# A change to a kernel

A Trainium2 kernel in raw Bass. Each change is traced through the code before it is run; then its result is given, and at the end why.

## The inputs

From the reference program:

~~~python
kernel_name = 'mk_sandwich_d1_jaxref_r8_2dea79'
~~~

The reference program's inputs, by name, type and shape:

~~~text
L0_attn_x: float32 [8, 256, 128]
L0_attn_Wk: float32 [128, 128]
L0_attn_bk: float32 [128]
L0_attn_Wq: float32 [128, 128]
L0_attn_bq: float32 [128]
L0_attn_Wv: float32 [128, 128]
L0_attn_bv: float32 [128]
L0_attn_Wlr: float32 [128, 1]
L0_attn_blr: float32 [1]
L0_attn_W1: float32 [128, 128]
L0_attn_b1: float32 [128]
L0_attn_W2: float32 [128, 128]
L0_attn_b2: float32 [128]
L0_ffn_ln_g: float32 [128]
L0_ffn_ln_b: float32 [128]
L0_ffn_rW: float32 [128, 8]
L0_ffn_rb: float32 [8]
L0_ffn_W1: float32 [8, 128, 256]
L0_ffn_b1: float32 [8, 256]
L0_ffn_W2: float32 [8, 256, 128]
L0_ffn_b2: float32 [8, 128]
~~~

## The kernel

This version passes the check below. Parts that the changes do not touch are left out, as marked.

~~~python
from contextlib import ExitStack
import concourse.bass as bass
from concourse import mybir
ALU = mybir.AluOpType
ACT = mybir.ActivationFunctionType
AX_X = mybir.AxisListType.X
F32 = mybir.dt.float32
F32R = mybir.dt.float32r
P = 128
BLOCK = 512
LN_EPS = 1e-5
LR = 0.01
# ... lines 13 to 15 left out
def widths(D, E, HF):
    packs = []
    for names in ((("Wk", D), ("Wv", D), ("W1", D), ("Wlr", D), ("blr", 1), ("vectors", 7 + E * HF // D)),
                  (("W2", D), ("W2T", D), ("Wq", D), ("rW", E), ("rb", E), ("b2", D))):
        pack, first = {}, 0
        for name, width in names:
            pack[name] = (first, width)
            first += width
        packs.append((pack, first))
    return packs
def memory_and_experts(nc, x, early, late, fW1, fW2, out):
    B, S, D = x.shape
    E, H, HF = fW1.shape
    N = B * S
    T = N // P
    NB = N // BLOCK
    TB = BLOCK // P
    C = HF // P
    assert D == P and H == P and T == NB * TB
    UB = E * C
    STEPS = NB * E
# ... lines 37 to 40 left out
    with ExitStack() as ctx:
        def sb(name, shape, dt=F32):
            return ctx.enter_context(nc.sbuf_tensor(name, shape, dt))
        def sem(name):
            return ctx.enter_context(nc.semaphore(name))
        bank = [ctx.enter_context(nc.psum_tensor(f"bank{i}", [P, BLOCK], F32)) for i in range(8)]
        x_tok = sb("x_tok", [P, T, D])
        xn_tok = sb("xn_tok", [P, T, D])
        x1_tok = xn_tok
# ... lines 50 to 59 left out
        k_tok = sb("k_tok", [P, T, D])
        h1_tok = sb("h1_tok", [P, T, D])
# ... lines 62 to 70 left out
        zT = alrT
        zt_tok = h1_tok
        z_hi = sb("z_hi", [P, N], F32R)
# ... lines 74 to 77 left out
        fW2_sb = sb("fW2_sb", [P, E * C * H])
        TE = TB * E
        w_parts = sb("w_parts", [P, NB, 4 * TE], F32R)
        wT = sb("wT", [P, NB * P], F32R)
        b2_raw = sb("b2_raw", [P, BLOCK])
        b2_diag = sb("b2_diag", [P, BLOCK], F32R)
        def buffers(*tensors):
            return [tensor[:, i * BLOCK:(i + 1) * BLOCK] for tensor in tensors for i in range(NB)]
        g_buf = buffers(sig1, h1T, k_tok[:].rearrange("p t d -> p (t d)"))
        G_RING = len(g_buf)
        y_tok = xnT[:].rearrange("p (t d) -> p t d", d=D)
# ... lines 89 to 92 left out
        def part(pack, at, name):
            first, width = at[name]
            return pack[:, first:first + width]
        wk_sb, wv_sb, w1_sb, wlr_b, blr_b, cols = (part(early_sb, early_at, n) for n in early_at)
        w2_sb, w2T_sb, wq_sb, rw_sb, rb_b, _ = (part(late_sb, late_at, n) for n in late_at)
        BK, BQ, BV, B1, B2, G, BB, FB1 = range(8)
# ... lines 99 to 101 left out
        gb = sb("gb", [P, 2, NB])
        gbs = sb("gbs", [P, 2])
        gb_tmp = sb("gb_tmp", [P, 2])
        bn = sb("bn", [P, 2])
        bn_half = sb("bn_half", [P, 1])
        stats = sb("stats", [P, T, 6])
        LX, LR_, L1, LZ, LY = range(5)
        mv = sb("mv", [P, 5, T, 2])
# ... lines 110 to 115 stand in the diff
        lg = sb("lg", [P, T, E + SORTED - TOP_K])
        ranked = sb("ranked", [P, T, SORTED])
        chosen = sb("chosen", [P, T, SORTED])
        marked = sb("marked", [P, T, E + SORTED - TOP_K])
        gate = sb("gate", [P, T, E])
        picked = sb("picked", [P, T, E])
        pair_sum = sb("pair_sum", [P, T])
        w_tok = sb("w_tok", [P, T, E])
        x_in = [sem(f"x_in{i}") for i in range(NB)]
        early_in, late_in, fw1_in, fw2_in = (sem(n) for n in ("early_in", "late_in", "fw1_in", "fw2_in"))
        out_done = sem("out_done")
        zeroed, ident_ready, half_ready, table_ready, rest_ready = (sem(n) for n in (
            "zeroed", "ident_ready", "half_ready", "table_ready", "rest_ready"))
        b2_zeroed, b2_in, b2_high, b2_ready, fw_hi_done, fw_lo_done = (sem(n) for n in (
            "b2_zeroed", "b2_in", "b2_high", "b2_ready", "fw_hi_done", "fw_lo_done"))
        dve_step = sem("dve_step")
        vpe_ready = [sem(f"vpe_ready{i}") for i in range(5)]
        rstd_ready = [sem(f"rstd_ready{i}") for i in range(5)]
        xn_ready, k_mm, kT_ready, v_mm, z1_mm, sig1_ready, nsig1_ready = (sem(n) for n in (
            "xn_ready", "k_mm", "kT_ready", "v_mm", "z1_mm", "sig1_ready", "nsig1_ready"))
        s1_done, h1_done, hv_done, alr_mm, alr_ready, z2_mm, sig2_ready, nsig2_ready, s2_done = (sem(n) for n in (
            "s1_done", "h1_done", "hv_done", "alr_mm", "alr_ready", "z2_mm", "sig2_ready", "nsig2_ready", "s2_done"))
        e_done, m2_done, dz2_done, dh1_mm, dh1_done, m1_done, dz1_done = (
            sem(n) for n in ("e_done", "m2_done", "dz2_done", "dh1_mm", "dh1_done", "m1_done", "dz1_done"))
        tr_mm, tr_out, q_mm, qT_ready, gw2_mm, gw1_mm, w2n_ready, w1n_ready, bn_ready = (
            sem(n) for n in ("tr_mm", "tr_out", "q_mm", "qT_ready", "gw2_mm", "gw1_mm",
                             "w2n_ready", "w1n_ready", "bn_ready"))
        rz1_mm, rs1_ready, rh1_done, rz2_mm, rs2_ready, r_done, r_tr = (sem(n) for n in (
            "rz1_mm", "rs1_ready", "rh1_done", "rz2_mm", "rs2_ready", "r_done", "r_tr"))
        x1_ready, zt_ready, zt_tr, zT_ready, zhi_done, zlo_done = (
            sem(n) for n in ("x1_ready", "zt_ready", "zt_tr",
                             "zT_ready", "zhi_done", "zlo_done"))
        lg_mm, gate_in, gate_ready, w_ready, w_high, w_low, w_tr, wT_ready = (sem(n) for n in (
            "lg_mm", "gate_in", "gate_ready", "w_ready", "w_high", "w_low", "w_tr", "wT_ready"))
        shift_ready, centred, lg_read, dp_done = (sem(n) for n in (
# ... lines 151 to 158 stand in the diff
        def wave(w):
            if w == NB:
                last = NB - 1
                yield from (("dh1", last), ("dz2", last), ("q", 0), ("gw2", last), ("dz1", last), ("q", 1),
                            ("gw1", last), ("q", 2), ("q", 3))
                return
            for what in WAVE:
                b = w + LAG[what]
                if 0 <= b < NB:
                    yield what, b
        TURNS = [("x", 0), ("x", 1), ("x", 2)]
        for w in range(NB + 1):
            TURNS += [step for step in wave(w) if step[0] in ("x", "k", "h1", "dz2", "dz1")]
        PARTS = [(TB * b, TB) for b in range(NB - 1)] + [(T - TB, TB // 2), (T - TB // 2, TB // 2)]
        def part_tiles(q):
            return slice(PARTS[q][0], sum(PARTS[q]))
        def turn(kind, b):
            return TURNS.index((kind, b))
# ... lines 177 to 184 stand in the diff
        CENTRE = 4
        def due(position, slot):
# ... lines 187 to 193 stand in the diff
            return range(RETRIEVED[p][0], sum(RETRIEVED[p]))
        def piece_span(p):
            return slice(RETRIEVED[p][0], sum(RETRIEVED[p]))
        def piece(tensor, p):
            return tensor[:, RETRIEVED[p][0] * P:sum(RETRIEVED[p]) * P]
        def piece_width(p):
            return RETRIEVED[p][1] * P
        def tiles(b):
            return range(TB * b, TB * b + TB)
        def cut(tensor, b):
            return tensor[:, b * BLOCK:(b + 1) * BLOCK]
        def tok(tensor, b):
            return tensor[:, TB * b:TB * b + TB, :]
        def col(i):
            return cols[:, i:i + 1]
# ... lines 209 to 212 left out
        def _(sp):
# ... lines 214 to 227 left out
            for first in range(0, P, E):
                t = first // E % TB
                sp.dma_start(b2_raw[first:first + E, t * H:(t + 1) * H],
                             late[0:E, b2_first:b2_first + b2_width]).then_inc(b2_in, 16)
            for q in range(len(PARTS)):
                sp.wait_ge(yn_done, q + 1)
                sp.dma_start(out_v[:, part_tiles(q), :], x1_tok[:, part_tiles(q), :]).then_inc(out_done, 16)
            sp.wait_ge(out_done, 16 * len(PARTS))
        @block.gpsimd
        def _(pool):
# ... lines 238 to 243 left out
            def rsqrt(ln, b, where=None):
                where = where or slice(TB * b, TB * b + TB)
                pool.wait_ge(vpe_ready[ln], b + 1)
                pool.tensor_tensor(rstd[:, ln, where], vpe[:, ln, where],
                                   minus_half[:, 0:where.stop - where.start],
                                   ALU.pow).then_inc(rstd_ready[ln], 1)
            rsqrt(LX, 0)
            rsqrt(LX, 1)
            rsqrt(LX, 2)
            rsqrt(LX, 3)
# ... lines 254 to 266 stand in the diff
            piece_rsqrt(LR_, 1)
            piece_rsqrt(LZ, 0)
# ... lines 269 to 274 stand in the diff
                    piece_rsqrt(LR_, b + 1)
                b = due(RESIDUAL, slot)
                if b:
                    piece_rsqrt(LZ, b + 1)
                    piece_rsqrt(L1, b + 1)
                b = due(Y_STATS, slot - E)
                if b:
                    rsqrt(LY, b - 1)
            for q in (NB - 1, NB):
                rsqrt(LY, q, part_tiles(q))
        @block.tensor
        def _(pe):
            def mm(out_, lhsT, rhs, start=True, stop=True):
                return pe.matmul(out_, lhsT, rhs, start=start, stop=stop)
            def transposed(kind, b, pieces):
# ... lines 290 to 292 left out
                for i in range(TB):
                    last = pe.transpose(bank[7][:, i * P:(i + 1) * P], pieces(i), ident[:])
                last.then_inc(tr_mm, 1)
            def feature_major_x(b):
                pe.wait_ge(xn_ready, b + 1)
                transposed("x", b, lambda i: xn_tok[:, TB * b + i, :])
# ... lines 299 to 308 left out
            def q_product(b):
                pe.wait_ge(late_in, 16)
                if b == 0:
                    pe.wait_ge(alr_ready, NB)
                if b == 1:
                    pe.wait_ge(hv_done, NB)
                if b >= len(Q_BANK):
                    pe.wait_ge(qT_ready, b - len(Q_BANK) + 1)
# ... lines 317 to 321 left out
            def alr_product(b):
                pe.wait_ge(kT_ready, min(b + 2, NB))
# ... lines 324 to 345 left out
            def gradient(into, left, right, b, kind, done):
                pe.wait_ge(tr_out, turn(kind, b) + 1)
                for t in tiles(b):
                    last = mm(into, left[:, t, :], right[:, t, :], start=(t == 0), stop=(t == T - 1))
                if b == NB - 1:
                    last.then_inc(done, 1)
            def keep_clock(scratch, count):
                for _ in range(count):
                    pe.transpose(bank[scratch][:, 0:P], ident[:], ident[:])
            pe.wait_ge(ident_ready, 1)
            keep_clock(6, WARM_UP)
# ... lines 357 to 374 left out
            for w in range(NB + 1):
                for what, b in wave(w):
                    if what in steps:
                        steps[what](b)
# ... lines 379 to 385 stand in the diff
                    pe.wait_ge(rs2_ready, 1)
                ins = mm(bank[RZ1[p]][:, where], w1n[:], piece(qT, p)[:, where])
                if last:
                    ins.then_inc(rz1_mm, 1)
            def rz1_product(p):
# ... lines 391 to 397 stand in the diff
                if p == 4:
                    pe.wait_ge(lg_read, 2)
                pe.wait_ge(rh1_done, p + 1)
# ... lines 401 to 409 stand in the diff
                mm(bank[RZ2[p]][:], w2n[:], piece(r_s1, p), start=False, stop=True).then_inc(rz2_mm, 1)
            def token_major_hidden(p):
                pe.wait_ge(rh1_done, p + 1)
                for i, t in enumerate(piece_tiles(p)):
                    mm(bank[R_BANK[p]][:, i * P:(i + 1) * P], r_h1T[:, t * P:(t + 1) * P], ident[:],
                       start=(i == 0), stop=False)
            def token_major_rest(p):
                pe.wait_ge(rs2_ready, p + 1)
                for i, t in enumerate(piece_tiles(p)):
                    last = mm(bank[R_BANK[p]][:, i * P:(i + 1) * P], r_s2[:, t * P:(t + 1) * P], ident[:],
                              start=False, stop=(i == HALF - 1))
                last.then_inc(r_tr, 1)
            def r_transpose(p):
                pe.wait_ge(r_done, p - 1)
                pe.wait_ge(lg_read, p - 1)
                if p == 3:
                    pe.wait_ge(tanh_ready, 1)
                for i, t in enumerate(piece_tiles(p)):
                    last = pe.transpose(bank[R_BANK[p]][:, i * P:(i + 1) * P], rT[:, t * P:(t + 1) * P], ident[:])
# ... lines 429 to 434 stand in the diff
                    pe.wait_ge(zT_ready, p)
                    pe.wait_ge(wT_ready, p - 1)
                for i, t in enumerate(piece_tiles(p)):
                    last = pe.transpose(bank[Z_BANK[p]][:, i * P:(i + 1) * P], zt_tok[:, t, :], ident[:])
                last.then_inc(zt_tr, 1)
            def logits(b):
                pe.wait_ge(zT_ready, b + 2)
                pe.wait_ge(x1_ready, b + 2)
                for i, t in enumerate(tiles(b)):
                    last = mm(bank[4][:, i * E:(i + 1) * E], zT[:, t * P:(t + 1) * P], rw_sb)
                last.then_inc(lg_mm, 1)
            def w_transpose(b):
                pe.wait_ge(w_low, b + 1)
                pe.wait_ge(zT_ready, b + 2)
                pe.transpose(bank[7][:, 0:P], w_parts[:, b, :].bitcast(F32), ident[:]).then_inc(w_tr, 1)
            def b2_term(b):
                if b == 0:
                    pe.wait_ge(b2_ready, 1)
                    pe.wait_ge(rs2_ready, 3)
                else:
# ... lines 455 to 461 stand in the diff
            rz2_product(0)
            token_major_hidden(0)
            rz2_product(1)
            token_major_rest(0)
            token_major_hidden(1)
# ... lines 467 to 477 stand in the diff
                mm(into, w_lo, a_hi, start=False, stop=False)
                return mm(into, w_hi, a_lo, start=False, stop=stop)
            def hidden(n):
                j, i = divmod(n, UB)
                s = slice(i * P, (i + 1) * P)
                if i == 0:
                    pe.wait_ge(zhi_done, j + 2)
                    pe.wait_ge(zlo_done, j + 2)
                if n >= len(H_BANK):
                    pe.wait_ge(g_done, n - len(H_BANK) + 1)
                product3(bank[H_BANK[n % len(H_BANK)]][:], fW1_hi[:, s], fW1_lo[:, s], cut(z_hi, j), cut(z_lo, j),
                         True, True).then_inc(h_mm, 1)
            def first_hidden():
                halves = [slice(h * HALF * P, (h + 1) * HALF * P) for h in range(2)]
                pe.wait_ge(x1_ready, 2)
                for h, where in enumerate(halves):
                    pe.wait_ge(zhi_done, h + 1)
                    for n in range(len(H_BANK)):
                        if h == 0 and n == 2:
                            pe.wait_ge(rs1_ready, 4)
# ... lines 498 to 504 stand in the diff
                        last = mm(bank[H_BANK[n]][:, where], fW1_hi[:, n * P:(n + 1) * P], z_lo[:, where],
                                  start=False, stop=(h == 1))
# ... lines 507 to 526 stand in the diff
                    first_hidden()
                    logits(0)
                elif slot + AHEAD < STEPS:
                    for n in range(C * (slot + AHEAD), C * (slot + AHEAD) + C):
                        if n >= len(H_BANK):
                            hidden(n)
                if slot == 0:
                    pe.wait_ge(fw2_in, 16)
                    pe.wait_ge(rs2_ready, 4)
                    pe.wait_ge(zT_ready, 2)
                if slot == 1:
# ... lines 538 to 545 stand in the diff
                    rz2_product(len(RETRIEVED) - 1)
                if due(R_TR, slot):
                    r_transpose(due(R_TR, slot) + 1)
                if due(Z_TR, slot):
                    z_transpose(due(Z_TR, slot) + 1)
# ... lines 551 to 555 left out
        def _(act):
            def copy(dst, src, s, **kw):
                act.activation(dst, src, ACT.Identity, **kw).then_inc(s, 1)
            def sigmoid(b, product, source, into, bias, s):
                act.wait_ge(product, b + 1)
                act.activation(cut(into, b), source[:], ACT.Sigmoid, bias=bias).then_inc(s, 1)
            def one_less(b, sig, into, ready, read, s):
# ... lines 563 to 566 left out
                act.activation(into[:, slot * BLOCK:(slot + 1) * BLOCK], cut(sig, b), ACT.Identity,
                               scale=-1.0, bias=1.0).then_inc(s, 1)
            def transposed(kind, b, into):
                n = turn(kind, b)
                act.wait_ge(tr_mm, n + 1)
                act.activation(into, bank3(7), ACT.Identity).then_inc(tr_out, 1)
            def xnT_out(b):
                transposed("x", b, cut(xnT, b).rearrange("p (t d) -> p t d", d=P))
            def kT_out(b):
                act.wait_ge(k_mm, b + 1)
                copy(cut(kT, b), bank[1][:], kT_ready, bias=col(BK))
            def sig1_out(b):
                sigmoid(b, z1_mm, bank[3], sig1, col(B1), sig1_ready)
            def nsig1_out(b):
                one_less(b, sig1, nsig1, sig1_ready, dz1_done, nsig1_ready)
            def sig2_out(b):
                sigmoid(b, z2_mm, bank[5], sig2, col(B2), sig2_ready)
            def nsig2_out(b):
                one_less(b, sig2, nsig2, sig2_ready, dz2_done, nsig2_ready)
            def fw1_high(piece):
                if piece == 0:
                    act.wait_ge(fw1_in, 16)
                s = slice(piece * E * HF // PIECES, (piece + 1) * E * HF // PIECES)
                copy(fW1_hi[:, s], fW_raw[:, s], fw_hi_done)
            def qT_out(b):
                act.wait_ge(q_mm, b + 1)
                copy(cut(qT, b), bank[Q_BANK[b % len(Q_BANK)]][:], qT_ready, bias=col(BQ))
# ... lines 594 to 614 left out
            for w in range(NB + 1):
                for what, b in wave(w):
                    if (what, b) == ("k", NB - 1):
# ... lines 618 to 620 left out
            def silu1(p):
                act.wait_ge(rz1_mm, p + 1)
                if p == 0:
                    act.wait_ge(bn_ready, 1)
                    act.wait_ge(dz1_done, NB)
                act.activation(piece(r_s1, p), bank[RZ1[p]][:, 0:piece_width(p)], ACT.Silu,
                               bias=bn[:, 0:1]).then_inc(rs1_ready, 1)
            def silu2(p):
# ... lines 629 to 634 stand in the diff
                copy(piece(z_hi, p), source, zhi_done, scale=col(G), bias=col(BB))
                copy(piece(zT, p), source, zT_ready, scale=col(G), bias=col(BB))
            def gate_tanh(b):
                act.wait_ge(gate_in, b + 1)
                act.activation(tok(gate, b), tok(gate, b), ACT.Tanh).then_inc(gate_ready, 1)
            def wT_out(b):
                act.wait_ge(w_tr, b + 1)
                copy(wT[:, b * P:(b + 1) * P], bank[7][:, 0:P], wT_ready)
            def last_silu():
# ... lines 644 to 646 left out
                act.activation(nsig1[:, 0:BLOCK], bank[RZ2[p]][:], ACT.Identity, scale=0.5,
                               bias=bn_half[:]).then_inc(halved, 1)
                act.activation(nsig2[:, 0:BLOCK], bank[RZ2[p]][:], ACT.Tanh, scale=0.5,
                               bias=bn_half[:]).then_inc(tanh_ready, 1)
            silu1(0)
            silu1(1)
            silu2(0)
            silu2(1)
            silu1(2)
# ... lines 656 to 664 stand in the diff
                    act.wait_ge(y_mm, (n - G_RING) // C + 1)
                act.activation(g_buf[n % G_RING], bank[H_BANK[n % len(H_BANK)]][:], ACT.Gelu,
                               bias=col(FB1 + n % UB)).then_inc(g_done, 1)
            def centre_residual(b):
                act.wait_ge(init_done, b + 1)
                act.wait_ge(shift_ready, b + 2)
                for t in tiles(b):
                    last = act.activation(x1_tok[:, t, :], x1_tok[:, t, :], ACT.Identity, bias=neg_shift[:, t:t + 1])
                last.then_inc(centred, 1)
            for slot in range(-AHEAD, STEPS):
                if slot + AHEAD < STEPS:
                    for c in range(C):
                        gelu(C * (slot + AHEAD) + c)
# ... lines 678 to 684 left out
                    centre_residual(slot // E)
                if due(Z_TR, slot):
                    zT_out(due(Z_TR, slot) + 1)
                if due(GATE, slot):
# ... lines 689 to 694 stand in the diff
            def step(ins):
                ins.then_inc(dve_step, 1)
                steps[0] += 1
                return steps[0]
# ... lines 699 to 702 left out
            def run(*pieces):
                pieces = list(pieces)
                while pieces:
                    pieces = [p for p in pieces if next(p, "end") != "end"]
            def span(b):
                return slice(TB * b, TB * b + TB)
            def statistics(ln, where, source):
                for i, t in enumerate(where):
                    last = dve.bn_stats(stats[:, t, :], source(i, t))
                yield from link(last)
                for t in where:
                    last = dve.bn_aggr(mv[:, ln, t, :], stats[:, t, :])
                yield from link(last)
            def plus_eps(ln, where):
                dve.tensor_scalar(vpe[:, ln, where], mv[:, ln, where, 1], LN_EPS, None,
                                  ALU.add).then_inc(vpe_ready[ln], 1)
            def normalise(ln, where, into, source, scale):
                for t in where:
                    last = dve.tensor_scalar(into[:, t, :], source[:, t, :], mv[:, ln, t, 0:1],
                                             scale[:, t:t + 1], ALU.subtract, ALU.mult)
                return last
            def x_stats(b):
                dve.wait_ge(x_in[b], 16)
                run(statistics(LX, tiles(b), lambda i, t: x_tok[:, t, :]))
                plus_eps(LX, span(b))
            def x_norm(b):
                dve.wait_ge(rstd_ready[LX], b + 1)
                normalise(LX, tiles(b), xn_tok, x_tok, rstd[:, LX, :]).then_inc(xn_ready, 1)
            def layer1(b):
                dve.wait_ge(sig1_ready, b + 1)
                dve.scalar_tensor_tensor(out=cut(s1, b), in0=bank[3][:], scalar=col(B1),
                                         in1=cut(sig1, b), op0=ALU.add, op1=ALU.mult).then_inc(s1_done, 1)
                dve.wait_ge(s1_done, b + 1)
                dve.tensor_tensor(cut(h1T, b), cut(s1, b), cut(kT, b), ALU.add).then_inc(h1_done, 1)
# ... lines 737 to 739 left out
            def layer1_slope(b):
                dve.wait_ge(nsig1_ready, b + 1)
                dve.scalar_tensor_tensor(out=ring(nsig1, b), in0=cut(s1, b), scalar=1.0, in1=ring(nsig1, b),
                                         op0=ALU.subtract, op1=ALU.mult).then_inc(m1_done, 1)
            def target(b):
                dve.wait_ge(v_mm, b + 1)
                dve.wait_ge(h1_done, b + 1)
                dve.scalar_tensor_tensor(out=cut(hvT, b), in0=bank[2][:], scalar=col(BV), in1=cut(h1T, b),
                                         op0=ALU.add, op1=ALU.subtract).then_inc(hv_done, 1)
            def layer2(b):
                dve.wait_ge(sig2_ready, b + 1)
                dve.scalar_tensor_tensor(out=cut(s2, b), in0=bank[5][:], scalar=col(B2),
                                         in1=cut(sig2, b), op0=ALU.add, op1=ALU.mult).then_inc(s2_done, 1)
                dve.wait_ge(s2_done, b + 1)
                dve.wait_ge(hv_done, b + 1)
                dve.tensor_tensor(cut(eT, b), cut(hvT, b), cut(s2, b), ALU.subtract).then_inc(e_done, 1)
                dve.wait_ge(nsig2_ready, b + 1)
                dve.scalar_tensor_tensor(out=ring(nsig2, b), in0=cut(s2, b), scalar=1.0, in1=ring(nsig2, b),
                                         op0=ALU.subtract, op1=ALU.mult).then_inc(m2_done, 1)
                dve.wait_ge(e_done, b + 1)
                dve.wait_ge(alr_ready, b + 1)
                dve.scalar_tensor_tensor(out=cut(dpT, b), in0=cut(eT, b), scalar=-GRAD_SCALE,
                                         in1=cut(alrT, b), op0=ALU.mult, op1=ALU.mult).then_inc(dp_done, 1)
                dve.wait_ge(dp_done, b + 1)
                dve.wait_ge(m2_done, b + 1)
                dve.scalar_tensor_tensor(out=cut(dz2T, b), in0=ring(nsig2, b), scalar=1.0, in1=cut(dpT, b),
                                         op0=ALU.add, op1=ALU.mult,
                                         accum_out=gb[:, 1, b:b + 1]).then_inc(dz2_done, 1)
            def fw1_low(piece):
                dve.wait_ge(fw_hi_done, piece + 1)
                s = slice(piece * E * HF // PIECES, (piece + 1) * E * HF // PIECES)
                dve.tensor_tensor(fW1_lo[:, s], fW_raw[:, s], fW1_hi[:, s].bitcast(F32),
                                  ALU.subtract).then_inc(fw_lo_done, 1)
            def layer1_back(b):
                dve.wait_ge(dh1_mm, b + 1)
                dve.tensor_tensor(cut(dh1T, b), bank[6][:], cut(dpT, b), ALU.add).then_inc(dh1_done, 1)
                dve.wait_ge(dh1_done, b + 1)
                dve.wait_ge(m1_done, b + 1)
                dve.scalar_tensor_tensor(out=cut(dz1T, b), in0=ring(nsig1, b), scalar=1.0, in1=cut(dh1T, b),
                                         op0=ALU.add, op1=ALU.mult,
                                         accum_out=gb[:, 0, b:b + 1]).then_inc(dz1_done, 1)
            def adam(new, old, g, tmp, rcp, ready):
                yield from link(dve.tensor_scalar(tmp, g, -1.0, ADAM_EPS, ALU.mult, ALU.add))
                yield from link(dve.scalar_tensor_tensor(out=tmp, in0=g, scalar=ADAM_EPS, in1=tmp, op0=ALU.add,
                                              op1=ALU.max))
                yield from link(dve.reciprocal(rcp, tmp))
                yield from link(dve.scalar_tensor_tensor(out=tmp, in0=g, scalar=-LR, in1=rcp, op0=ALU.mult, op1=ALU.mult))
                last = dve.scalar_tensor_tensor(out=new, in0=old, scalar=1.0 - LR * WD, in1=tmp,
                                                op0=ALU.mult, op1=ALU.add)
# ... lines 789 to 797 left out
            for w in range(NB + 1):
                if w < NB:
# ... lines 800 to 802 left out
                else:
                    x_norm(NB - 1)
                if w < NB:
                    target(w)
                    layer1_slope(w)
                if w < NB - 1:
                    fw1_low(w)
                if w < NB:
                    layer2(w)
            fw1_low(NB - 1)
            dve.wait_ge(late_in, 16)
            dve.wait_ge(gw2_mm, 1)
            dve.wait_ge(dz1_done, NB)
# ... lines 816 to 828 stand in the diff
                dve.tensor_tensor(piece(r_h1T, p), piece(r_s1, p), piece(qT, p), ALU.add).then_inc(rh1_done, 1)
            def retrieved_sum(p):
                if p == len(RETRIEVED) - 1:
                    dve.wait_ge(last_s2_done, 1)
                else:
                    dve.wait_ge(rs2_ready, p + 1)
                dve.wait_ge(rh1_done, p + 1)
                dve.tensor_tensor(piece(rT, p), piece(r_s2, p), piece(r_h1T, p), ALU.add).then_inc(r_done, 1)
            def half_of_bias():
                dve.tensor_scalar(bn_half[:], bn[:, 1:2], 0.5, None, ALU.mult).then_inc(half_bias, 1)
            def last_product():
                dve.wait_ge(halved, 1)
                dve.wait_ge(tanh_ready, 1)
                dve.scalar_tensor_tensor(out=piece(r_s2, len(RETRIEVED) - 1), in0=nsig2[:, 0:BLOCK], scalar=1.0,
                                         in1=nsig1[:, 0:BLOCK], op0=ALU.add, op1=ALU.mult).then_inc(last_s2_done, 1)
# ... lines 844 to 847 left out
            def residual(p):
                where = piece_span(p)
                dve.wait_ge(rstd_ready[LR_], p + 1)
                for i, t in enumerate(piece_tiles(p)):
                    last = dve.scalar_tensor_tensor(out=x1_tok[:, t, :], in0=bank[R_BANK[p]][:, i * P:(i + 1) * P],
                                                    scalar=rstd[:, LR_, t:t + 1], in1=x_tok[:, t, :],
                                                    op0=ALU.mult, op1=ALU.add)
# ... lines 855 to 857 left out
                yield from statistics(L1, piece_tiles(p), lambda i, t: x1_tok[:, t, :])
                dve.tensor_scalar(vpe[:, LZ, where], mv[:, L1, where, 1], 1.0 + LN_EPS, LN_EPS * LN_EPS,
                                  ALU.mult, ALU.add).then_inc(vpe_ready[LZ], 1)
            def residual_rest(p):
                where = piece_span(p)
                plus_eps(L1, where)
                dve.scalar_tensor_tensor(out=neg_shift[:, where], in0=mv[:, LR_, where, 0], scalar=-1.0,
                                         in1=rstd[:, LR_, where], op0=ALU.mult,
                                         op1=ALU.mult).then_inc(shift_ready, 1)
# ... lines 867 to 872 stand in the diff
                                  ALU.subtract).then_inc(zlo_done, 1)
            def choose(b):
                if b == 0:
                    dve.wait_ge(rest_ready, 2)
                dve.wait_ge(lg_mm, b + 1)
                dve.tensor_tensor(lg[:, span(b), 0:E], bank[4][:, 0:TB * E].rearrange("p (t e) -> p t e", e=E),
                                  rb_b.unsqueeze(1).to_broadcast([P, TB, E]), ALU.add).then_inc(lg_read, 1)
# ... lines 880 to 884 left out
                copied = step(dve.tensor_scalar(chosen[:, span(b), 0:TOP_K], ranked[:, span(b), 0:TOP_K], 1.0, None,
                                                ALU.mult))
                yield from link(dve.tensor_tensor(pair_sum[:, span(b)], ranked[:, span(b), 0],
                                                  ranked[:, span(b), 1], ALU.add))
                dve.scalar_tensor_tensor(out=tok(gate, b),
                                         in0=pair_sum[:, span(b)].unsqueeze(2).to_broadcast([P, TB, E]),
                                         scalar=-0.5, in1=lg[:, span(b), 0:E], op0=ALU.mult,
                                         op1=ALU.add).then_inc(gate_in, 1)
# ... lines 893 to 898 left out
                yield from link(dve.tensor_scalar(tok(picked, b), tok(picked, b), 0.5, None, ALU.mult))
            def route(b):
                dve.wait_ge(gate_ready, b + 1)
                dve.scalar_tensor_tensor(out=tok(w_tok, b), in0=tok(gate, b), scalar=1.0, in1=tok(picked, b),
                                         op0=ALU.add, op1=ALU.mult).then_inc(w_ready, 1)
                yield
                dve.wait_ge(w_ready, b + 1)
                weight = tok(w_tok, b).rearrange("p t e -> p (t e)").unsqueeze(1).to_broadcast([P, 2, TE])
                parts = w_parts[:, b, :].rearrange("p (i k c) -> p i k c", i=2, c=TE)
                dve.tensor_scalar(parts[:, :, 0, :], weight, 1.0, None, ALU.mult).then_inc(w_high, 1)
                yield
                dve.wait_ge(w_high, b + 1)
                dve.tensor_tensor(parts[:, :, 1, :], weight, parts[:, :, 0, :].bitcast(F32),
                                  ALU.subtract).then_inc(w_low, 1)
            def start_sum(j):
                dve.wait_ge(b2_mm, j + 1)
                dve.wait_ge(rstd_ready[L1], j + 2)
                for i, t in enumerate(tiles(j)):
                    last = dve.scalar_tensor_tensor(out=y_tok[:, t, :], in0=x1_tok[:, t, :],
                                                    scalar=rstd[:, L1, t:t + 1],
                                                    in1=bank[B2_BANK][:, i * P:(i + 1) * P],
                                                    op0=ALU.mult, op1=ALU.add)
                last.then_inc(init_done, 1)
            def add_expert(m):
                j, e = divmod(m, E)
                dve.wait_ge(y_mm, m + 1)
                if e:
                    dve.wait_ge(acc_done, m)
                else:
                    dve.wait_ge(w_ready, j + 1)
                    dve.wait_ge(init_done, j + 1)
                for i, t in enumerate(tiles(j)):
                    last = dve.scalar_tensor_tensor(out=y_tok[:, t, :],
                                                    in0=bank[Y_BANK[m % len(Y_BANK)]][:, i * P:(i + 1) * P],
# ... lines 933 to 953 stand in the diff
                dve.wait_ge(centred, where.start // TB + 1)
                for t in range(where.start, where.stop):
                    last = dve.tensor_scalar(y_tok[:, t, :], y_tok[:, t, :], mv[:, LY, t, 0:1],
                                             rstd[:, LY, t:t + 1], ALU.subtract, ALU.mult)
                yield from link(last)
                dve.tensor_tensor(x1_tok[:, where, :], x1_tok[:, where, :], y_tok[:, where, :],
                                  ALU.add).then_inc(yn_done, 1)
            hidden_sum(0)
            hidden_sum(1)
            run(norm_r(0))
            run(norm_r(1))
            run(residual(0))
# ... lines 966 to 982 stand in the diff
                    hidden_sum(3)
                    hidden_sum(4)
                if due(R_SUM, slot):
                    p = due(R_SUM, slot) + 1
# ... lines 987 to 991 left out
                if due(NORM_R, slot):
                    run(norm_r(due(NORM_R, slot) + 1))
                if due(RESIDUAL, slot):
                    run(residual(due(RESIDUAL, slot) + 1))
# ... lines 996 to 998 left out
                if due(Y_STATS, slot - E):
                    run(y_stats(due(Y_STATS, slot - E) - 1))
                if due(Z_LOW, slot):
                    z_low(due(Z_LOW, slot) + 1)
                if due(Y_NORM, slot - E):
                    run(y_norm(due(Y_NORM, slot - E) - 1))
                if due(CHOOSE, slot):
# ... lines 1006 to 1017 stand in the diff
    import concourse.bacc as _bacc
    from concourse import mybir as _mybir
    from concourse.bass_utils import run_bass_kernel_spmd as _run
    a = {name[3:]: _np.asarray(value) for name, value in inputs.items()}
    E, D, HF = a["ffn_W1"].shape
    vectors = [a[f"attn_{n}"] for n in ("bk", "bq", "bv", "b1", "b2")] + [a["ffn_ln_g"], a["ffn_ln_b"]]
    parts = {
# ... lines 1025 to 1027 left out
        "W2": a["attn_W2"], "W2T": a["attn_W2"].T, "Wq": a["attn_Wq"], "rW": a["ffn_rW"],
# ... lines 1029 to 1032 left out
    early, late = (_np.concatenate([parts[n] for n in at], axis=1) for at, _ in widths(D, E, HF))
# ... lines 1034 to 1047 left out
~~~

## The check

Each version is built for the chip and then run in the instruction-level simulator with its race detector on. The run must end, and the outputs must be finite and agree with the reference within bounds. A version can fail by a data race, a semaphore race, a deadlock, NaN or inf, wrong values, a read of memory that it has not written, or a refusal by the build. The simulator fills memory that was never written with NaN and refuses most reads of bytes that still belong to an earlier tile.

## Change 1, to the kernel above

~~~diff
--- before.py
+++ after.py
@@ -110,6 +110,7 @@
         vpe = sb("vpe", [P, 5, T])
         rstd = sb("rstd", [P, 5, T])
         neg_shift = sb("neg_shift", [P, T])
+        neg_mean = sb("neg_mean", [P, T])
         minus_half = sb("minus_half", [P, TB])
         TOP_K, SORTED = 2, 8
         NO_MATCH = -3.0e38
@@ -151,8 +152,8 @@
             "shift_ready", "centred", "lg_read", "dp_done"))
         half_bias, halved, tanh_ready, last_s2_done = (sem(n) for n in (
             "half_bias", "halved", "tanh_ready", "last_s2_done"))
-        h_mm, g_done, y_mm, b2_mm, init_done, acc_done, yn_done = (sem(n) for n in (
-            "h_mm", "g_done", "y_mm", "b2_mm", "init_done", "acc_done", "yn_done"))
+        h_mm, g_done, y_mm, b2_mm, init_done, acc_done, yn_done, mean_ready, y_centred = (sem(n) for n in (
+            "h_mm", "g_done", "y_mm", "b2_mm", "init_done", "acc_done", "yn_done", "mean_ready", "y_centred"))
         WAVE = ["dh1", "dz2", "z2", "h1", "n2", "z1", "alr", "gw2", "dz1", "v", "gw1", "k", "n1", "kp", "x", "fw"]
         LAG = {"dh1": -1, "dz2": -1, "z2": 0, "h1": 0, "n2": 0, "z1": 1, "alr": 0, "gw2": -1, "dz1": -1,
                "v": 1, "gw1": -1, "k": 0, "n1": 1, "kp": 2, "x": 3, "fw": 1}
@@ -177,8 +178,10 @@
         WARM_UP = 28
         Q_BANK = (1, 2)
         H_BANK, Y_BANK, B2_BANK = (0, 1, 5), (6, 2), 3
-        LAST_BANK = (4, 7)
+        LAST_BANK = (6, 2, 4, 7)
         HALF = TB // 2
+        LAST = 4
+        WHOLE = STEPS - LAST
         AHEAD = 2
         R_SUM, NORM_R, RESIDUAL, NORM_Z, Y_STATS, Y_NORM, Z_LOW, CHOOSE, ROUTE = -1, 0, 1, 2, 2, 3, 4, 5, 6
         R_TR, Z_TR, LOGITS, GATE, W_TR, B2_TERM = 0, 3, 4, 5, 7, 8
@@ -187,7 +190,7 @@
             b, rest = divmod(slot - position, E)
             return b + 1 if rest == 0 and 0 <= b < NB - 1 else None
         RETRIEVED = [(0, HALF), (HALF, HALF)] + [(TB * b, TB) for b in range(1, NB)]
-        RZ1, RZ2 = (3, 5, 7, 5, 6), (6, 2, 3, 2, 4)
+        RZ1, RZ2 = (3, 5, 1, 5, 6), (6, 2, 7, 3, 4)
         R_BANK, Z_BANK = (4, 0, 4, 4, 4), (7, 6, 7, 7, 7)
         HIDDEN_SUM, LAST_RZ2, LAST_TANH = 3, 6, 7
         def piece_tiles(p):
@@ -254,13 +257,6 @@
             pool.memset(lg[:], NO_MATCH).then_inc(rest_ready, 1)
             pool.memset(chosen[:], NO_MATCH).then_inc(rest_ready, 1)
             pool.memset(b2_raw[:], 0.0).then_inc(b2_zeroed, 1)
-            pool.wait_ge(b2_in, 16 * P // E)
-            pool.wait_ge(w1n_ready, 1)
-            pool.tensor_scalar(b2_diag[:], b2_raw[:], 1.0, 0.0, ALU.mult, ALU.add).then_inc(b2_high, 1)
-            pool.wait_ge(b2_high, 1)
-            pool.tensor_tensor(b2_diag[2 * TE:, :], b2_raw[2 * TE:, :], b2_diag[2 * TE:, :].bitcast(F32),
-                               ALU.subtract).then_inc(b2_ready, 1)
-            pool.wait_ge(b2_ready, 1)
             def piece_rsqrt(ln, p):
                 rsqrt(ln, p, piece_span(p))
             piece_rsqrt(LR_, 0)
@@ -269,6 +265,12 @@
             piece_rsqrt(LZ, 1)
             piece_rsqrt(L1, 0)
             piece_rsqrt(L1, 1)
+            pool.wait_ge(b2_in, 16 * P // E)
+            pool.tensor_scalar(b2_diag[:], b2_raw[:], 1.0, 0.0, ALU.mult, ALU.add).then_inc(b2_high, 1)
+            pool.wait_ge(b2_high, 1)
+            pool.tensor_tensor(b2_diag[2 * TE:, :], b2_raw[2 * TE:, :], b2_diag[2 * TE:, :].bitcast(F32),
+                               ALU.subtract).then_inc(b2_ready, 1)
+            pool.wait_ge(b2_ready, 1)
             for slot in range(-AHEAD, STEPS):
                 b = due(NORM_R, slot)
                 if b:
@@ -379,7 +381,7 @@
             def rz1_part(p, where, last):
                 if p == 0:
                     pe.wait_ge(w1n_ready, 1)
-                pe.wait_ge(qT_ready, max(p, 1))
+                pe.wait_ge(qT_ready, {0: 1, 1: 1, 2: 3, 3: 3, 4: NB}[p])
                 if p == 3:
                     pe.wait_ge(rs1_ready, 2)
                 if p == 4:
@@ -391,7 +393,6 @@
                 rz1_part(p, slice(0, piece_width(p)), True)
             def rz2_product(p):
                 if p == 0:
-                    pe.wait_ge(w2n_ready, 1)
                     pe.wait_ge(dh1_done, NB)
                 if p == 1:
                     pe.wait_ge(qT_ready, NB)
@@ -401,9 +402,10 @@
                 mm(bank[RZ2[p]][:, 0:piece_width(p)], w2n[:], piece(r_h1T, p)).then_inc(rz2_mm, 1)
             def rz2_query(p):
                 if p == 2:
+                    pe.wait_ge(w2n_ready, 1)
+                    pe.wait_ge(qT_ready, 2)
+                if p == 3:
                     pe.wait_ge(rs1_ready, 1)
-                if p == 3:
-                    pe.wait_ge(rs2_ready, 2)
                 mm(bank[RZ2[p]][:], w2n[:], piece(qT, p), start=True, stop=False)
             def rz2_rest(p):
                 pe.wait_ge(rs1_ready, p + 1)
@@ -429,6 +431,8 @@
                 last.then_inc(r_tr, 1)
             def z_transpose(p):
                 pe.wait_ge(zt_ready, p + 1)
+                if p == 0:
+                    pe.wait_ge(rs2_ready, 3)
                 if p == 1:
                     pe.wait_ge(rs1_ready, 5)
                 if p >= 2:
@@ -455,7 +459,7 @@
                     pe.wait_ge(init_done, b)
                 pe.wait_ge(wT_ready, b + 1)
                 mm(bank[B2_BANK][:], wT[:, b * P:(b + 1) * P], b2_diag[:]).then_inc(b2_mm, 1)
-            keep_clock(7, 6)
+            rz2_query(2)
             rz1_product(0)
             rz1_product(1)
             rz1_part(2, slice(0, HALF * P), False)
@@ -467,11 +471,11 @@
             token_major_rest(1)
             rz1_part(2, slice(HALF * P, BLOCK), True)
             rz1_product(3)
-            rz2_query(2)
             rz2_rest(2)
             rz1_product(4)
+            rz2_query(3)
+            rz2_rest(3)
             z_transpose(0)
-            rz2_query(3)
             z_transpose(1)
             def product3(into, w_hi, w_lo, a_hi, a_lo, start, stop):
                 mm(into, w_hi, a_hi, start=start, stop=False)
@@ -498,7 +502,6 @@
                         s = slice(n * P, (n + 1) * P)
                         mm(bank[H_BANK[n]][:, where], fW1_hi[:, s], z_hi[:, where], start=(h == 0), stop=False)
                         mm(bank[H_BANK[n]][:, where], fW1_lo[:, s], z_hi[:, where], start=False, stop=False)
-                rz2_rest(3)
                 for h, where in enumerate(halves):
                     pe.wait_ge(zlo_done, h + 1)
                     for n in range(len(H_BANK)):
@@ -507,20 +510,25 @@
                         if h:
                             last.then_inc(h_mm, 1)
             def output(m):
-                e = m % E
-                into = bank[Y_BANK[m % len(Y_BANK)]]
                 pe.wait_ge(g_done, C * m + C)
                 if m >= len(Y_BANK):
                     pe.wait_ge(acc_done, m - len(Y_BANK) + 1)
-                for i in range(TB):
-                    if m == STEPS - 1:
-                        into = bank[LAST_BANK[i // HALF]]
-                        if i == HALF:
-                            last.then_inc(y_mm, 1)
+                token_tiles(m, bank[Y_BANK[m % len(Y_BANK)]], range(TB))
+            def token_tiles(m, into, where):
+                e = m % E
+                for i in where:
                     for c in range(C):
                         last = mm(into[:, i * P:(i + 1) * P], g_buf[(C * m + c) % G_RING][:, i * P:(i + 1) * P],
                                   fW2_sb[:, (e * C + c) * H:(e * C + c + 1) * H], start=(c == 0), stop=(c == C - 1))
                 last.then_inc(y_mm, 1)
+            def output_pair(k):
+                half, m = k // LAST, WHOLE + k % LAST
+                pe.wait_ge(g_done, C * m + C)
+                if k < len(Y_BANK):
+                    pe.wait_ge(acc_done, WHOLE - len(Y_BANK) + k + 1)
+                elif k >= len(LAST_BANK):
+                    pe.wait_ge(acc_done, WHOLE + k - len(LAST_BANK) + 1)
+                token_tiles(m, bank[LAST_BANK[k % len(LAST_BANK)]], range(half * HALF, half * HALF + HALF))
             pe.wait_ge(fw_lo_done, PIECES)
             for slot in range(-AHEAD, STEPS):
                 if slot == -AHEAD:
@@ -538,8 +546,13 @@
                     b2_term(0)
                 if due(B2_TERM, slot):
                     b2_term(due(B2_TERM, slot))
-                if slot >= 0:
+                if 0 <= slot < WHOLE:
                     output(slot)
+                if slot >= WHOLE:
+                    output_pair(slot - WHOLE)
+                if slot == STEPS - 1:
+                    for k in range(LAST, 2 * LAST):
+                        output_pair(k)
                 if slot == 0:
                     w_transpose(0)
                 if slot == LAST_RZ2:
@@ -629,6 +642,9 @@
                 act.wait_ge(rz2_mm, p + 1)
                 act.activation(piece(r_s2, p), bank[RZ2[p]][:, 0:piece_width(p)], ACT.Silu,
                                bias=bn[:, 1:2]).then_inc(rs2_ready, 1)
+            def z_high(p):
+                act.wait_ge(zt_tr, p + 1)
+                copy(piece(z_hi, p), bank[Z_BANK[p]][:, 0:piece_width(p)], zhi_done, scale=col(G), bias=col(BB))
             def zT_out(p):
                 act.wait_ge(zt_tr, p + 1)
                 source = bank[Z_BANK[p]][:, 0:piece_width(p)]
@@ -656,9 +672,9 @@
             silu1(3)
             silu2(2)
             silu1(4)
-            zT_out(0)
-            zT_out(1)
             silu2(3)
+            z_high(0)
+            z_high(1)
             def gelu(n):
                 act.wait_ge(h_mm, n + 1)
                 if n >= G_RING:
@@ -689,6 +705,11 @@
                     gate_tanh(due(GATE, slot))
                 if due(W_TR, slot):
                     wT_out(due(W_TR, slot))
+            for q in (NB - 1, NB):
+                act.wait_ge(mean_ready, q - NB + 2)
+                for t in range(part_tiles(q).start, part_tiles(q).stop):
+                    last = act.activation(y_tok[:, t, :], y_tok[:, t, :], ACT.Identity, bias=neg_mean[:, t:t + 1])
+                last.then_inc(y_centred, 1)
         @block.vector
         def _(dve):
             steps = [0]
@@ -816,13 +837,9 @@
             run(link(dve.tensor_reduce(gbs[:], gb[:], AX_X, ALU.add)))
             second = adam(w2n[:], w2_sb, bank[0][:, 0:P], adam_tmp[:, 0, :], adam_tmp[:, 1, :], w2n_ready)
             biases = adam(bn[:], cols[:, B1:B1 + 2], gbs[:], gb_tmp[:], gb[:, 0, 0:2], bn_ready)
-            for _ in range(4):
-                next(second)
-                next(biases)
-            run(biases)
+            run(second, biases)
             dve.wait_ge(gw1_mm, 1)
             run(adam(w1n[:], w1_sb, bank[4][:, 0:P], adam_tmp[:, 2, :], adam_tmp[:, 3, :], w1n_ready))
-            run(second)
             def hidden_sum(p):
                 dve.wait_ge(rs1_ready, p + 1)
                 dve.wait_ge(qT_ready, NB)
@@ -867,6 +884,10 @@
             def norm_z(p):
                 dve.wait_ge(rstd_ready[LZ], p + 1)
                 normalise(L1, piece_tiles(p), zt_tok, x1_tok, rstd[:, LZ, :]).then_inc(zt_ready, 1)
+            def z_feature_major(p):
+                dve.wait_ge(zhi_done, p + 1)
+                dve.tensor_scalar(piece(zT, p), bank[Z_BANK[p]][:, 0:piece_width(p)], col(G), col(BB),
+                                  ALU.mult, ALU.add).then_inc(zT_ready, 1)
             def z_low(p):
                 dve.wait_ge(zT_ready, p + 1)
                 dve.tensor_tensor(piece(z_lo, p), piece(zT, p), piece(z_hi, p).bitcast(F32),
@@ -933,21 +954,36 @@
                                                     scalar=w_tok[:, t, e:e + 1], in1=y_tok[:, t, :],
                                                     op0=ALU.mult, op1=ALU.add)
                 last.then_inc(acc_done, 1)
-            def add_last_expert(half):
-                dve.wait_ge(y_mm, STEPS + half)
-                dve.wait_ge(acc_done, STEPS - 1)
+            def add_pair(k):
+                half, m = k // LAST, WHOLE + k % LAST
+                dve.wait_ge(y_mm, WHOLE + k + 1)
+                dve.wait_ge(acc_done, WHOLE if k == LAST else WHOLE + k)
                 for i in range(half * HALF, half * HALF + HALF):
                     t = T - TB + i
                     last = dve.scalar_tensor_tensor(out=y_tok[:, t, :],
-                                                    in0=bank[LAST_BANK[half]][:, i * P:(i + 1) * P],
-                                                    scalar=w_tok[:, t, E - 1:E], in1=y_tok[:, t, :],
+                                                    in0=bank[LAST_BANK[k % len(LAST_BANK)]][:, i * P:(i + 1) * P],
+                                                    scalar=w_tok[:, t, m % E:m % E + 1], in1=y_tok[:, t, :],
                                                     op0=ALU.mult, op1=ALU.add)
                 last.then_inc(acc_done, 1)
             def y_stats(q):
                 first, count = PARTS[q]
-                dve.wait_ge(acc_done, (first // TB + 1) * E + (1 if q == NB else 0))
+                dve.wait_ge(acc_done, (first // TB + 1) * E + (LAST if q == NB else 0))
                 yield from statistics(LY, range(first, first + count), lambda i, t: y_tok[:, t, :])
                 plus_eps(LY, part_tiles(q))
+            def y_centre(q):
+                where = part_tiles(q)
+                dve.tensor_scalar(neg_mean[:, where], mv[:, LY, where, 0], -1.0, None,
+                                  ALU.mult).then_inc(mean_ready, 1)
+            def y_last(q):
+                where = part_tiles(q)
+                dve.wait_ge(y_centred, q - NB + 2)
+                dve.wait_ge(rstd_ready[LY], q + 1)
+                dve.wait_ge(centred, NB)
+                for t in range(where.start, where.stop):
+                    last = dve.scalar_tensor_tensor(out=x1_tok[:, t, :], in0=y_tok[:, t, :],
+                                                    scalar=rstd[:, LY, t:t + 1], in1=x1_tok[:, t, :],
+                                                    op0=ALU.mult, op1=ALU.add)
+                last.then_inc(yn_done, 1)
             def y_norm(q):
                 where = part_tiles(q)
                 dve.wait_ge(rstd_ready[LY], q + 1)
@@ -966,17 +1002,19 @@
             run(residual(1))
             norm_z(0)
             norm_z(1)
+            z_feature_major(0)
+            z_low(0)
+            z_feature_major(1)
+            z_low(1)
             residual_rest(0)
             residual_rest(1)
-            z_low(0)
-            z_low(1)
             run(choose(0))
             run(route(0))
             for slot in range(-AHEAD, STEPS):
                 if slot >= 0:
                     if slot % E == 0:
                         start_sum(slot // E)
-                    if slot < STEPS - 1:
+                    if slot < WHOLE:
                         add_expert(slot)
                 if slot == HIDDEN_SUM:
                     half_of_bias()
@@ -1006,12 +1044,18 @@
                     run(choose(due(CHOOSE, slot)))
                 if due(ROUTE, slot):
                     run(route(due(ROUTE, slot)))
-            add_last_expert(0)
+            for k in range(LAST):
+                add_pair(k)
             run(y_stats(NB - 1))
-            add_last_expert(1)
+            y_centre(NB - 1)
+            add_pair(LAST)
+            add_pair(LAST + 1)
+            y_last(NB - 1)
+            for k in range(LAST + 2, 2 * LAST):
+                add_pair(k)
             run(y_stats(NB))
-            run(y_norm(NB - 1))
-            run(y_norm(NB))
+            y_centre(NB)
+            y_last(NB)
 _OUTS = [((8, 256, 128), 'float32')]
 def kernel(**inputs):
     import numpy as _np
~~~

### Trace

1. Hunks in order.
 - New SBUF `neg_mean [P,T]`; new semaphores `mean_ready`, `y_centred`.
 - `LAST_BANK` becomes (6,2,4,7); `LAST=4`, `WHOLE=STEPS-4`. `RZ1[2]` moves from bank 7 to 1; `RZ2[2]` from 3 to 7; `RZ2[3]` from 2 to 3.
 - Pool: the `b2_diag` block moves after the first rsqrts and loses its `w1n_ready` wait.
 - PE: new `qT_ready` thresholds; `w2n_ready` wait moved into `rz2_query(2)`, which now opens the phase in place of `keep_clock(7, 6)`; `rz2_query(3)` and `rz2_rest(3)` go before `z_transpose(0)`; `z_transpose(0)` waits `rs2_ready` 3.
 - PE: the last four experts run as eight half outputs.
 - ACT: `z_high(0)`, `z_high(1)` after `silu2(3)`; a tail that centres `y_tok`.
 - DVE: Adam order, `z_feature_major`, earlier `z_low`, `add_pair`, `y_centre`, `y_last`.

2. Sizes. The output is 8x256x128, so N=2048, T=16, NB=4, TB=4. `w_transpose` takes 4*TE columns as P partitions, so TE=32, E=8, STEPS=32, WHOLE=28. G_RING=12. C: `first_hidden` issues n=0..2 and slot -2 issues nothing else, so C=4 would leave n=3 unissued; C is at most 3.

3. Does the opening `rz2_query(2)` hit live data in bank 7? It was the transpose bank. `gradient` waits `tr_out` for turn+1, and gw1 of block 3 covers the last turn (dz1, 3), so ACT has drained it. It reads `w2n` (waited) and `piece(qT,2)`, columns 512:1024, block 1, `qT_ready` 2. The group stays open until `rz2_rest(2)`. Writes between them: rz1 0,1,2,3 in banks 3,5,1,5; rz2 products in 6,2; token major in 4,0. None is in bank 7, so no start flag clears its bits.

4. Bank 1 for `RZ1[2]`: the previous user is q(2), since Q_BANK alternates 1,2,1,2. Its drain is `qT_ready` 3, exactly the new threshold. p=3 reads block 2, threshold 3; p=4 reads block 3, threshold 4. Next user of bank 1 is `first_hidden` n=1, with no explicit wait for `silu1(2)`. Is that a collision? `rz2_rest(2)` waited `rs1_ready` 3 earlier on the same queue. Closed.

5. Bank 3 for `RZ2[3]`: `rz2_query(3)` waits `rs1_ready` 1, the drain of RZ1[0]. Next user is `b2_term(0)`, whose `rs2_ready` wait is only for 3, while the reader `silu2(3)` gives 4. Could it overwrite? It is issued in slot 1, and slot 0 holds `pe.wait_ge(rs2_ready, 4)`. Closed. Bank 2 (`RZ2[1]`) is next used by output(1), behind the same wait. Bank 6: rz2(0) waits `dh1_done` 4, rz1(4) waits `rs2_ready` 1, z_transpose(1) waits `rs1_ready` 5. Bank 7: z_transpose(0) waits `rs2_ready` 3, the drain of RZ2[2]. `rz2_product(0)` lost its `w2n_ready` wait, but PE met it first in `rz2_query(2)`.

6. Cycle check at the front. ACT: silu1(3), silu2(2), silu1(4), silu2(3), z_high(0), z_high(1). PE: rz1(3), rest(2), rz1(4), query(3), rest(3), z_transpose(0), z_transpose(1). silu2(3) needs `rz2_mm` 4, given by rest(3), which needs `rs1_ready` 4 from silu1(3); rz1(4) needs silu2(0). DVE norm_z needs Pool's LZ rsqrts, ahead of the L1 ones. DVE then waits `zhi_done`, makes zT and z_lo, and only then `residual_rest`, for which Pool's L1 rsqrt waits. Pool's b2 work follows; it needs only the DMAs. No cycle. `b2_diag` and `b2_raw` are tensors of their own, and `b2_ready` still guards the PE read.

7. zT for pieces 0 and 1. ACT reads bank 7 or 6, increments `zhi_done`; DVE waits it before reading the same bank, so the two readers cannot collide. `zT_ready` is now raised by DVE twice and later by ACT. Could ACT's increment meet a wait for 2? ACT's zT_out(2) waits `zt_tr` 3, and z_transpose(2) waits `zT_ready` 2. All ordered. w_transpose(0) (bank 7) and output(0) (bank 6) both stand behind `zT_ready` 2, raised after both readers. `col(G)`, `col(BB)` are fp32 pointer scalars in SBUF with one PSUM tensor input, legal by the PSUM page of the Trainium skill. Rounding: z_hi uses one fused rounding and zT may use two; z_lo = zT - z_hi absorbs that. zT is `alrT`, whose `dpT` reads are on DVE and waited through `dh1_done`.

8. Adam: `run(second, biases)` uses separate temporaries; bank 0 is ready by `gw2_mm`. w2n is written earlier than before; its allocation is in lines left out, so no alias can be judged. R_BANK[1]=0 is reached only after PE waited `w2n_ready`.

9. Last experts on PE. Slot 28, k=0, bank 6: wait `acc_done` 27, expert 26's drain. k=1, bank 2: 28, expert 27's. k=2, bank 4, no acc wait: last user logits(3) at slot 20, read by choose(3) at DVE slot 21. PE has seen `w_low` 4 in w_transpose(3), slot 23, which follows that read. k=3, bank 7: w_transpose(3) was drained by `wT_ready` 4, waited in b2_term(3), slot 24. k=4: `acc_done` 29 = add_pair(0). k=7: 32 = add_pair(3). Each matches its bank's previous reader.

10. Can gelu overwrite a g buffer that the second halves still need? Four experts must fit in 12 buffers: 4C<=12 holds for C<=3. For C=2, n=63 waits `y_mm` (51//2)+1 = 26, below 29. For C=3, n=95 waits 83//3+1 = 28. `y_mm` up to 28 comes from whole outputs. Closed.

11. DVE side. Slots up to 27 call add_expert, giving `acc_done` 28. add_pair(0): `y_mm` 29, `acc_done` 28. k=3: 32 and 31, leaving 32. y_stats(3), tiles 12,13: waits 4*8=32. add_pair(4): `y_mm` 33, `acc_done` 28, tiles 14,15 last written by expert 27. k=5: 33. k=7 leaves 36; y_stats(4) waits 32+4=36. Weight columns are m%8 = 4..7, each half once per expert: values complete.

12. Tail. `plus_eps` and `y_centre` both read `mv` behind the `link` ending `statistics` (link's body is left out). `neg_mean` is written for 12:14, `mean_ready` 1; ACT waits q-4+2 = 1, adds the bias in place, `y_centred` 1; y_last(3) waits 1, `rstd_ready[LY]` 4, `centred` 4. For q=4: 2, 2, rstd 5. Pool supplies LY 0..2 in its loop and 3, 4 after. x1 + rstd*(y-mean) equals the old form. `yn_done` runs 3, 4, 5 for SP. Between y_centre(3) and y_last(3), DVE touches only tiles 14,15, so ACT's in-place write of 12,13 is alone. Each pass of ACT's tail waits on nothing DVE issues after the `y_last` that waits for that pass.

13. Weighing. No fault was met. The riskiest access is `b2_term(0)` into bank 3 with its stale threshold of 3, closed by `pe.wait_ge(rs2_ready, 4)` at slot 0; next is bank 4 at k=2, closed through w_transpose(3)'s `w_low` wait. What remains is aliasing in left-out allocations. The forecast is a pass.

Verdict before the run: it passes the check (chance of passing: 87 in 100).

### Result

The version passed the check. It also gave the right result on a Trainium2 chip.

## Why change 1 passed

A near version failed with a data race:

~~~text
PsumBankConflict: PSUM bank conflict (core 0): PE WRITE(bank1) and the earlier Activation READ(bank1) both use PSUM bank 1, partitions 0-31, and nothing orders them: the earlier instruction is Activation instruction #53 and engine PE is only synchronized with Activation instructions through #52.
Prior Instruction I-1279 : ACT Activation wait:S[q_mm]>=3 out=[dt.float32@qT_set+1024:[[2048, 128], [1, 512]]] in=[dt.float32@bank1_set:[[512, 128], [1, 512]], dt.float32@early_sb_set+514:[[536, 128], [1, 1]], 1, 0] func=ActivationFunctionType.Identity  update:S[qT_ready]++1
[cut]
~~~

From that version to this one:

~~~diff
--- before.py
+++ after.py
@@ -382,5 +382,5 @@
                 if p == 0:
                     pe.wait_ge(w1n_ready, 1)
-                pe.wait_ge(qT_ready, max(p, 1))
+                pe.wait_ge(qT_ready, {0: 1, 1: 1, 2: 3, 3: 3, 4: NB}[p])
                 if p == 3:
                     pe.wait_ge(rs1_ready, 2)
~~~

The tightest new place is PSUM bank 1. `RZ1` moves piece 2 from bank 7 to bank 1, and `Q_BANK = (1, 2)` puts query product 2 in that same bank. ACT drains it in `qT_out(2)`, which raises `qT_ready` to 3.

Piece 2 multiplies only query block 1, so its data need `qT_ready` 2. The bank needs 3. The near version kept `pe.wait_ge(qT_ready, max(p, 1))`, which gives 2 for p=2. Its message names the ACT read of bank1 that waits `q_mm` >= 3 and writes `qT_set+1024`, block 2, with PE synchronized one ACT instruction short (#52, not #53). That pins the missing third increment.

The version here writes `{0: 1, 1: 1, 2: 3, 3: 3, 4: NB}[p]`. Of these values only p=2 differs from the old formula. In the kernel before the change, piece 2 used bank 7, which no query product writes, so 2 was enough there.

The deciding rule is in the skill's PSUM page and the message: two engines must be ordered on a bank and quadrant, whatever the addresses. On a chip an overlap would raise `PSUM_COLLISION`; the near version was not run on one.

The trace in hindsight. The forecast was right. Step 4 decided it: it named query product 2 as bank 1's previous user and `qT_ready` 3 as its drain, which is the pair in the near version's message.

Recounted: `acc_done` 27, 28, 29 and 32 on PE for k=0, 1, 4 and 7; 32 and 36 for the last two `y_stats`; gelu waits 26 and 28.

Step 3 leans on the left-out step table before the retrieval phase, step 8 leaves the allocation of `w2n` open, and step 12 relies on the unseen body of `link`. The simulator's pass settles those doubts for the checker, and the separate chip run gave the right result.

To carry over. When a PSUM product is moved to another bank, find that bank's last reader on another engine and check that the existing wait reaches that reader's increment; a threshold chosen for the operand's data can be one too low for the bank.
